# A change to a kernel

A Trainium2 kernel in raw Bass for eight cores. Each change is traced through the code before it is run; then its result is given, and at the end why.

## The inputs

From the reference program:

~~~python
kernel_name = 'mk_sandwich_d1_jaxref_2048_fb4429'
def setup_inputs(seed: int = 0):
    np.random.seed(seed)
    _w = jnp.asarray
    def _L0_attn_setup():
        import jax, jax.numpy as jnp
        import numpy as np
        DIM = 2048
        HEADS = 32
        WINDOW = 8
        B = 4
        N = 197
        def _local_mask(w, n):
            i = jnp.arange(n)[:, None]
            j = jnp.arange(n)[None, :]
            d = jnp.abs(i - j).astype(jnp.float32)
            in_win = (j >= i - w) & (j < i + w)
            return jnp.where(in_win, (w - d / 2.0) / w, 0.0)
        key = jax.random.key(seed)
        k1, k2, k3, k4 = jax.random.split(key, 4)
        x = jax.random.normal(k1, (B, N, DIM), dtype=jnp.float32)
        qkv_w = jax.random.normal(k2, (3 * DIM, DIM), dtype=jnp.float32) * 0.02
        proj_w = jax.random.normal(k3, (DIM, DIM), dtype=jnp.float32) * 0.02
        proj_b = jax.random.normal(k4, (DIM,), dtype=jnp.float32) * 0.02
        return {'x': x, 'qkv_w': qkv_w, 'proj_w': proj_w, 'proj_b': proj_b}
    _L0_attn_in = _L0_attn_setup()
    def _L0_ffn_setup():
        import jax, jax.numpy as jnp
        import numpy as np
        D_IN = 2048
        D_OUT = 2048
        EPS = 1e-05
        key = jax.random.key(seed)
        k_x, k_w = jax.random.split(key)
        x = jax.random.normal(k_x, (8, 2048, D_IN), dtype=jnp.float32)
        weight = jax.random.normal(k_w, (D_OUT, D_IN), dtype=jnp.float32)
        gamma = jnp.ones((D_OUT,), dtype=jnp.float32)
        beta = jnp.zeros((D_OUT,), dtype=jnp.float32)
        ln_weight = jnp.ones((D_IN,), dtype=jnp.float32)
        ln_bias = jnp.zeros((D_IN,), dtype=jnp.float32)
        return {'x': x, 'weight': weight, 'gamma': gamma, 'beta': beta, 'ln_weight': ln_weight, 'ln_bias': ln_bias}
    _L0_ffn_in = _L0_ffn_setup()
    _d = {
        "L0_attn_x": _L0_attn_in["x"],
        "L0_attn_qkv_w": _L0_attn_in["qkv_w"],
        "L0_attn_proj_w": _L0_attn_in["proj_w"],
        "L0_attn_proj_b": _L0_attn_in["proj_b"],
        "L0_ffn_weight": _L0_ffn_in["weight"],
        "L0_ffn_gamma": _L0_ffn_in["gamma"],
        "L0_ffn_beta": _L0_ffn_in["beta"],
        "L0_ffn_ln_weight": _L0_ffn_in["ln_weight"],
        "L0_ffn_ln_bias": _L0_ffn_in["ln_bias"],
    }
    _x0 = _d["L0_attn_x"]
    _d["L0_attn_x"] = jax.random.normal(jax.random.fold_in(jax.random.key(seed), 1), (1, 8192, 2048), dtype=_x0.dtype)
    del _x0
    return _d
~~~

## The kernel

This version passes the check below. Parts that the changes do not touch are left out, as marked.

~~~python
import numpy as np
import ml_dtypes
import concourse.bass as bass
import concourse.mybir as mybir
# ... lines 5 to 10 stand in the diff
D = 2048
HD = 64
NCORES = 8
OWN = 1024
HALO = 8
NT = 8
TOK = 1152
KWIN = 144
TOKQ = 1056
SW = NT * 2 * KWIN
NEG = -1.0e30
EPS = 1e-5
SEQ = 8192
NB = 512
HALFW = 8 * NB
FULLW = 16 * NB
class Count:
    def __init__(self, nc, name):
        self.sem = nc.alloc_semaphore(name)
        self.n = 0
    def on(self, inst):
        self.n += 1
        inst.then_inc(self.sem, 1)
        return self.n
def build_program():
    nc = bass.Bass("TRN2", target_bir_lowering=False)
    x_hbm = nc.dram_tensor("x_shard", [OWN + 2 * HALO, D], F32, kind="ExternalInput").ap()
# ... lines 38 to 40 left out
    ffn_wt = nc.dram_tensor("ffn_wt", [D, D], F32, kind="ExternalInput").ap()
    bias_bc = nc.dram_tensor("bias_bc", [3, 128, D], F32, kind="ExternalInput").ap()
    lnwb_bc = nc.dram_tensor("lnwb_bc", [2, 128, D], BF16, kind="ExternalInput").ap()
    masks = nc.dram_tensor("masks", [2, 128, SW], BF16, kind="ExternalInput").ap()
    ident_in = nc.dram_tensor("ident", [128, 128], BF16, kind="ExternalInput").ap()
    y_hbm = nc.dram_tensor("y_scratch", [OWN, D], F32, kind="Internal").ap()
    sc_scr = nc.dram_tensor("sc_scr", [1], F32, kind="Internal").ap()
    out_hbm = nc.dram_tensor("out", [OWN, D], F32, kind="ExternalOutput").ap()
    def sem(name):
        return nc.alloc_semaphore(name)
    def wblock(w, ng, hh):
        return w.rearrange("(k pp) o -> pp k o", pp=128)[:, hh * 8:(hh + 1) * 8, ng * NB:(ng + 1) * NB]
    ident = nc.alloc_sbuf_tensor("identb", [128, 128], BF16)
    stats = nc.alloc_sbuf_tensor("stats", [128, 80], F32)
    scalev = nc.alloc_sbuf_tensor("scalev", [128, 1], F32)
    nhalf = nc.alloc_sbuf_tensor("nhalf", [128, 1], F32)
    accD = nc.alloc_sbuf_tensor("accD", [128, 32], F32)
    def st(par, i):
        return stats[:, par * 8 + i:par * 8 + i + 1]
    ident_in_sem = sem("ident_in")
    zeroed = sem("zeroed")
    def vec_stats(v, own, pars, sums, sq_done, sq_base, var_ready):
        last = 0
        for par, source in zip(pars, sums):
            last = own.on(v.reduce_sum(st(par, 0), source, axis=AX.X))
        v.wait_ge(own.sem, last)
        for par in pars:
            last = own.on(v.tensor_scalar(st(par, 2), st(par, 0), 1.0 / D, None, ALU.mult))
        v.wait_ge(own.sem, last)
        for par in pars:
            own.on(v.tensor_mul(st(par, 3), st(par, 2), st(par, 2)))
        for i, par in enumerate(pars):
            v.wait_ge(sq_done, sq_base + i + 1)
            last = own.on(v.tensor_scalar(st(par, 4), st(par, 1), 1.0 / D, None, ALU.mult))
        v.wait_ge(own.sem, last)
        for par in pars:
            v.tensor_scalar(st(par, 4), st(par, 4), st(par, 3), EPS, ALU.subtract, ALU.add).then_inc(var_ready, 1)
    def act_rstd(s, own, pars, var_ready, var_base, rstd_ready):
        last = 0
        for i, par in enumerate(pars):
            s.wait_ge(var_ready, var_base + i + 1)
            last = own.on(s.activation(st(par, 3), st(par, 4), AF.Ln))
# ... lines 83 to 90 stand in the diff
                           nc.sbuf_tensor("VTOK", [128, 9 * D], BF16))
    QT, KT, VTOK = qt_cm.__enter__(), kt_cm.__enter__(), vt_cm.__enter__()
    with (
        nc.sbuf_tensor("xbuf", [128, 3 * D], F32) as xbuf,
        nc.sbuf_tensor("lnbf", [128, 3 * D], BF16) as lnbf,
        nc.sbuf_tensor("sqdump", [128, 3 * D], F32) as sqdump,
        nc.psum_tensor([128, 1024], BF16) as tpa0,
        nc.psum_tensor([128, 1024], BF16) as tpa1,
        nc.Block() as blk,
    ):
# ... lines 101 to 104 left out
        x_in = [sem(f"x_in{u}") for u in range(9)]
        halo_zero = sem("halo_zero")
        sq_done = sem("a_sq_done")
        var_ready = sem("a_var_ready")
        rstd_ready = sem("a_rstd_ready")
        applied = sem("a_applied")
        half_tr = sem("a_half_transposed")
        ev_v = sem("a_evacuated_v")
        ev_s = sem("a_evacuated_s")
        v_own = Count(nc, "a_v_own")
        s_own = Count(nc, "a_s_own")
# ... lines 116 to 121 left out
        def evac(u, half):
            src = tpa[half][:].rearrange("p (k c) -> p k c", c=128)
            return [(lnT3[:, half * 8:(half + 1) * 8, do:do + wd], src[:, :, so:so + wd]) for so, do, wd in pieces(u)]
        @blk.gpsimd
        def _(g):
            g.memset(lnT3[:, :, 1040:TOK], 0.0).then_inc(zeroed, 1)
            g.memset(nhalf[:], -0.5).then_inc(zeroed, 1)
            g.memset(xbuf[:, 0:D], 0.0).then_inc(halo_zero, 1)
        @blk.sync
        def _(q):
            q.dma_start(out=ident[:], in_=ident_in).then_inc(ident_in_sem, 16)
            q.wait_ge(halo_zero, 1)
            q.dma_start(out=xbuf[0:8, 0:D], in_=x_hbm[0:8, :]).then_inc(x_in[0], 16)
            q.dma_start(out=xbuf[64:72, 0:D], in_=x_hbm[OWN + HALO:OWN + 2 * HALO, :]).then_inc(x_in[0], 16)
            for u in range(1, 9):
                if prev_in_slot[u] is not None:
                    q.wait_ge(applied, prev_in_slot[u] + 1)
                    q.wait_ge(sq_done, prev_in_slot[u] + 1)
                q.dma_start(out=xs(u), in_=x_hbm[HALO + 128 * (u - 1):HALO + 128 * u, :]).then_inc(x_in[u], 16)
        @blk.scalar
        def _(s):
            s.wait_ge(zeroed, 2)
            s.wait_ge(halo_zero, 1)
            for us in groups:
                for u in us:
                    s.wait_ge(x_in[u], 32 if u == 0 else 16)
                    s.activation(sqdump[:, slot_of[u] * D:(slot_of[u] + 1) * D], xs(u), AF.Square,
                                 accum_out=st(slot_of[u], 1)).then_inc(sq_done, 1)
                act_rstd(s, s_own, [slot_of[u] for u in us], var_ready, us[0], rstd_ready)
                for u in us:
                    s.wait_ge(half_tr, 2 * u + 2)
                    for dst, src in evac(u, 1):
                        last = s.copy(dst, src)
                    last.then_inc(ev_s, 1)
        @blk.vector
        def _(v):
            v.wait_ge(zeroed, 2)
            v.wait_ge(halo_zero, 1)
            for us in groups:
                for u in us:
                    v.wait_ge(x_in[u], 32 if u == 0 else 16)
                vec_stats(v, v_own, [slot_of[u] for u in us], [xs(u) for u in us], sq_done, us[0], var_ready)
                for u in us:
                    if prev_in_slot[u] is not None:
                        v.wait_ge(half_tr, 2 * prev_in_slot[u] + 2)
# ... lines 167 to 174 left out
        def _(t):
            t.wait_ge(ident_in_sem, 16)
            for u in range(9):
                t.wait_ge(applied, u + 1)
                for half in range(2):
                    if u:
                        t.wait_ge(ev_v if half == 0 else ev_s, u)
                    for k8 in range(8):
                        kc = half * 8 + k8
                        last = t.transpose(tpa[half][:, k8 * 128:(k8 + 1) * 128],
                                           ls(u)[:, kc * 128:(kc + 1) * 128], ident[:])
                    last.then_inc(half_tr, 1)
    with (
        nc.sbuf_tensor("wstage", [128, 2 * D], F32) as wstage,
        nc.sbuf_tensor("wbf", [128, 2 * D], BF16) as wbf,
        nc.psum_tensor([128, 512], F32) as qk0,
        nc.psum_tensor([128, 512], F32) as qk1,
        nc.psum_tensor([128, 512], F32) as qk2,
        nc.psum_tensor([128, 512], F32) as qk3,
        nc.psum_tensor([128, 512], F32) as qk4,
        nc.psum_tensor([128, 512], F32) as qk5,
# ... lines 196 to 198 left out
        w_in = [sem("qk_w_in0"), sem("qk_w_in1")]
        cast = sem("qk_cast")
        strip_mm = sem("qk_strip_mm")
        ev_v = sem("qk_evacuated_v")
        ev_s = sem("qk_evacuated_s")
# ... lines 204 to 210 left out
        def _(q):
            for m in range(32):
                if m >= 2:
                    q.wait_ge(cast, m - 1)
                q.dma_start(out=wstage[:, (m % 2) * D:(m % 2 + 1) * D],
                            in_=qk_strips[m].rearrange("p k c -> p (k c)")).then_inc(w_in[m % 2], 16)
        @blk.vector
        def _(v):
            for m in range(32):
                par = m % 2
                v.wait_ge(w_in[par], 16 * (m // 2 + 1))
                if m >= 2:
                    v.wait_ge(strip_mm, m - 1)
                v.tensor_copy(wbf[:, par * D:(par + 1) * D], wstage[:, par * D:(par + 1) * D]).then_inc(cast, 1)
                v.wait_ge(strip_mm, m + 1)
                for dst, src in strip(m)[0::2]:
                    last = v.tensor_copy(dst, src)
                last.then_inc(ev_v, 1)
        @blk.scalar
        def _(s):
            for m in range(32):
                s.wait_ge(strip_mm, m + 1)
                dst, src = strip(m)[1]
                s.copy(dst, src).then_inc(ev_s, 1)
# ... lines 235 to 257 left out
        w_in = [sem("v_w_in0"), sem("v_w_in1")]
        cast = sem("v_cast")
        tile_mm = sem("v_tile_mm")
        ev_v = sem("v_evacuated_v")
        ev_s = sem("v_evacuated_s")
# ... lines 263 to 266 left out
        def _(q):
            for i in range(8):
                if i >= 2:
                    q.wait_ge(cast, i - 1)
                q.dma_start(out=vstage[:, (i % 2) * HALFW:(i % 2 + 1) * HALFW],
                            in_=wblock(v_w, i // 2, i % 2)).then_inc(w_in[i % 2], 16)
# ... lines 273 to 286 left out
        def _(s):
            for ng in range(4):
                for vt in range(1, 9, 2):
                    s.wait_ge(tile_mm, 9 * ng + vt + 1)
                    dst, src = vtile(9 * ng + vt)
                    s.copy(dst, src).then_inc(ev_s, 1)
# ... lines 293 to 308 left out
    with (
# ... lines 310 to 317 left out
        nc.psum_tensor([128, 512], F32) as sp3,
        nc.psum_tensor([128, 1024], BF16) as tpc0,
        nc.psum_tensor([128, 1024], BF16) as tpc1,
        nc.psum_tensor([128, 512], F32) as oc0,
        nc.psum_tensor([128, 512], F32) as oc1,
        nc.Block() as blk,
    ):
# ... lines 325 to 341 left out
        v_own = Count(nc, "att_v_own")
# ... lines 343 to 353 left out
        def _(t):
            for k in range(18):
                if k >= 2:
# ... lines 357 to 370 left out
                    for g4 in range(4):
# ... lines 372 to 384 left out
                        last.then_inc(o_mm, 1)
# ... lines 386 to 396 left out
        def _(v):
            v.wait_ge(mask_in, 32)
            for k in range(17):
                if k >= 1:
                    ph = k - 1
                    v.wait_ge(biased, 8 * ph + 8)
                    v.reduce_max(negmx(ph), tap3(ph), axis=AX.X, negate=True).then_inc(maxed, 1)
                    v.wait_ge(exped, ph + 1)
                    done = v_own.on(v.reduce_sum(negmx(ph), tap3(ph), axis=AX.X))
                    v.wait_ge(v_own.sem, done)
                    v.reciprocal(rccol(ph), negmx(ph)).then_inc(recip, 1)
                if k < 16:
# ... lines 409 to 411 left out
                    for i, (h2, b) in enumerate(units):
# ... lines 413 to 416 left out
        @blk.gpsimd
        def _(g):
# ... lines 419 to 439 left out
        @blk.scalar
        def _(s):
            for k in range(18):
                if k >= 2:
                    ph = k - 2
                    for g4 in range(4):
# ... lines 446 to 449 left out
                        s.copy(ptbuf[:, g4 * 1024:g4 * 1024 + 512], tbanks[g4 % 2][:, 0:512])
                        s.copy(ptbuf[0:16, g4 * 1024 + 512:g4 * 1024 + 1024],
                               tbanks[g4 % 2][0:16, 512:1024]).then_inc(p_ev, 1)
                    for ob in range(2):
                        s.wait_ge(o_mm, 4 * ph + 2 + ob + 1)
                        s.copy(lnT[:, ph * TOK + 8 + ob * 512:ph * TOK + 8 + ob * 512 + 512],
                               obanks[ob][:]).then_inc(o_ev, 1)
                if 1 <= k <= 16:
                    ph = k - 1
                    s.wait_ge(shifted, ph + 1)
                    s.activation(tap(ph), tap(ph), AF.Exp).then_inc(exped, 1)
# ... lines 461 to 499 stand in the diff
                if i >= 2:
# ... lines 501 to 811 stand in the diff
               L0_ffn_weight, L0_ffn_gamma, L0_ffn_beta, L0_ffn_ln_weight,
               L0_ffn_ln_bias):
    bf = ml_dtypes.bfloat16
    x = np.ascontiguousarray(np.asarray(L0_attn_x, dtype=np.float32)[0])
    qkv_w = np.asarray(L0_attn_qkv_w, dtype=np.float32)
    W2 = np.ascontiguousarray(qkv_w[:4096].T)
    qk_strips = np.ascontiguousarray(
        W2.reshape(16, 128, 32, 128).transpose(2, 1, 0, 3))
    v_w = np.ascontiguousarray(qkv_w[4096:].T)
    proj_wt = np.ascontiguousarray(np.asarray(L0_attn_proj_w, np.float32).T)
    ffn_wt = np.ascontiguousarray(np.asarray(L0_ffn_weight, np.float32).T)
    bias_bc = np.ascontiguousarray(np.stack([
# ... lines 824 to 827 left out
    lnwb_bc = np.ascontiguousarray(np.stack([
# ... lines 829 to 831 left out
    ident = np.eye(128, dtype=bf)
    xp = np.zeros((SEQ + 2 * HALO, D), np.float32)
    xp[HALO:HALO + SEQ] = x
    x_shards = [np.ascontiguousarray(xp[c * OWN: c * OWN + OWN + 2 * HALO])
# ... lines 836 to 853 left out
    shared = {
        "qk_strips": qk_strips, "v_w": v_w, "proj_wt": proj_wt,
        "ffn_wt": ffn_wt, "bias_bc": bias_bc, "lnwb_bc": lnwb_bc,
        "ident": ident,
# ... lines 858 to 873 left out
~~~

## The check

Each version is built for the chip and then run in the instruction-level simulator with its race detector on. The run must end, and the outputs must be finite and agree with the reference within bounds. A version can fail by a data race, a semaphore race, a deadlock, NaN or inf, wrong values, a read of memory that it has not written, or a refusal by the build. The simulator fills memory that was never written with NaN and refuses most reads of bytes that still belong to an earlier tile. The race detector takes semaphore waits and drains, with what follows from them, as order. Queue order serves between TensorE's matmuls and transposes, except in the row-tile case below; on another engine it does not order a compute instruction's write after an earlier compute instruction's read, whatever the distance. It also counts as data races, when nothing orders them, two engines on one PSUM bank and 32-partition quadrant, reads included; two matmuls from different row tiles of one tiling mode into one bank and quadrant; and two Pool instructions in which different Q7 cores both read or both write the same 16 partitions, the cores being counted from each operand's start partition. A wait on an engine's compute instruction covers its earlier compute instructions. Most reads of SBUF or PSUM bytes last written under another tensor's name are refused, padding included.

## Change 1, to the kernel above

~~~diff
--- before.py
+++ after.py
@@ -5,6 +5,7 @@
 from concourse.bass_utils import run_bass_kernel_spmd
 F32 = mybir.dt.float32
 BF16 = mybir.dt.bfloat16
+FP8 = mybir.dt.float8e4
 AF = mybir.ActivationFunctionType
 ALU = mybir.AluOpType
 AX = mybir.AxisListType
@@ -83,8 +84,7 @@
         s.wait_ge(own.sem, last)
         for par in pars:
             s.activation(st(par, 5), st(par, 3), AF.Exp, scale=nhalf[:]).then_inc(rstd_ready, 1)
-    big_lnT = nc.sbuf_tensor("lnT", [128, 16 * TOK], BF16)
-    lnT = big_lnT.__enter__()
+    lnT = nc.alloc_sbuf_tensor("lnT", [128, 16 * TOK], BF16)
     lnT3 = lnT[:].rearrange("p (k c) -> p k c", c=TOK)
     qt_cm, kt_cm, vt_cm = (nc.sbuf_tensor("QT", [128, 16 * TOKQ], BF16),
                            nc.sbuf_tensor("KT", [128, 16 * TOKQ], BF16),
@@ -461,39 +461,101 @@
     vt_cm.__exit__(None, None, None)
     kt_cm.__exit__(None, None, None)
     qt_cm.__exit__(None, None, None)
+    LEAD = 3
+    SLOTS = 1 + (NT - LEAD) + NT
+    FFN0 = 1 + NT - LEAD
+    NBANK = 6
+    HS = 1024
+    Wp = nc.alloc_sbuf_tensor("Wp", [128, 16 * D], BF16)
+    wp_at = nc.sbuf_base - 16 * D * 2
+    Wf = nc.alloc_sbuf_tensor("Wf", [128, 16 * D], FP8)
+    wf_at = nc.sbuf_base - 16 * D
+    pwstage = nc.alloc_sbuf_tensor_at("pwstage", [128, 2 * HALFW], F32, offset=wf_at)
+    gam = nc.alloc_sbuf_tensor_at("gam", [128, D], F32, offset=wp_at)
+    bet = nc.alloc_sbuf_tensor_at("bet", [128, D], F32, offset=wp_at + 4 * D)
+    fbuf = nc.alloc_sbuf_tensor_at("fbuf", [128, 3 * D], F32, offset=wp_at + 8 * D)
+    ybuf = nc.alloc_sbuf_tensor_at("ybuf", [128, 2 * D], F32, offset=wp_at + 20 * D)
     with (
-        nc.sbuf_tensor("x1", [128, NT * D], F32) as x1,
+        nc.sbuf_tensor("abuf", [128, 4 * D], F32) as abuf,
+        nc.sbuf_tensor("xre", [128, D], F32) as xre,
+        nc.sbuf_tensor("fwstage", [128, 2 * HS], F32) as fwstage,
+        nc.sbuf_tensor("xnb", [128, 2 * D], BF16) as xnb,
         nc.sbuf_tensor("projb", [128, D], F32) as projb,
-        nc.sbuf_tensor("pwstage", [128, 2 * HALFW], F32) as pwstage,
-        nc.sbuf_tensor("pwbf", [128, 2 * FULLW], BF16) as pwbf,
-        nc.sbuf_tensor("xre", [128, 2 * D], F32) as xre,
-        nc.sbuf_tensor("sqdump2", [128, 2 * D], F32) as sqdump2,
-        nc.psum_tensor([128, 512], F32) as dp0,
-        nc.psum_tensor([128, 512], F32) as dp1,
+        nc.sbuf_tensor("lnw", [128, D], BF16) as lnw,
+        nc.sbuf_tensor("lnb", [128, D], BF16) as lnb,
+        nc.sbuf_tensor("amaxc", [128, 32], F32) as amaxc,
+        nc.sbuf_tensor("tst", [128, NT * 16], F32) as tst,
+        nc.sbuf_tensor("srow", [1, 1], F32) as srow,
+        nc.psum_tensor([128, NBANK * NB], F32) as mbank,
+        nc.psum_tensor([128, 1024], BF16) as tpe0,
+        nc.psum_tensor([128, 1024], BF16) as tpe1,
         nc.Block() as blk,
     ):
-        dbanks = [dp0, dp1]
-        projb_in = sem("projb_in")
+        tpe = [tpe0, tpe1]
+        lead = [("p", t_, ng) for ng in range(4) for t_ in range(LEAD)]
+        rest = [("p", t_, ng) for t_ in range(LEAD, NT) for ng in range(4)]
+        ffn = [("f", t_, ng) for t_ in range(NT) for ng in range(4)]
+        gidx = {g: i for i, g in enumerate(lead + rest + ffn)}
+        vec_in = [sem(f"vec_in{i}") for i in range(3)]
+        gb_in = [sem("gam_in"), sem("bet_in")]
         w_in = [sem("p_w_in0"), sem("p_w_in1")]
         cast = sem("p_cast")
-        tile_mm = sem("p_tile_mm")
-        ev = sem("p_evac")
-        xre_in = [sem("xre_in0"), sem("xre_in1")]
-        sq_done = sem("p_sq_done")
-        var_ready = sem("p_var_ready")
-        rstd_ready = sem("p_rstd_ready")
-        x1_done = sem("x1_done")
-        y_out = sem("y_out")
-        v_own = Count(nc, "p_v_own")
-        s_own = Count(nc, "p_s_own")
-        @blk.gpsimd
-        def _(g):
-            g.dma_start(out=projb[:], in_=bias_bc[0]).then_inc(projb_in, 16)
-            for t_ in range(NT):
-                g.wait_ge(x1_done, t_ + 1)
-                g.dma_start(out=y_hbm[128 * t_:128 * t_ + 128, :],
-                            in_=x1[:, t_ * D:(t_ + 1) * D]).then_inc(y_out, 16)
-            g.wait_ge(y_out, 16 * NT)
+        fw_in = [sem("f_w_in0"), sem("f_w_in1")]
+        signed = sem("f_signed")
+        amaxed = sem("f_amaxed")
+        group_mm = sem("t_group_mm")
+        evacd = sem("t_evacd")
+        x_in = sem("t_x_in")
+        a_sq = sem("t_a_sq")
+        a_var = sem("t_a_var")
+        a_rstd = sem("t_a_rstd")
+        y_made = sem("t_y_made")
+        y_out = sem("t_y_out")
+        y_sq = sem("t_y_sq")
+        y_var = sem("t_y_var")
+        y_rstd = sem("t_y_rstd")
+        xn_made = sem("t_xn_made")
+        half_tr = sem("t_half_transposed")
+        tev_v = sem("t_tr_evac_v")
+        tev_s = sem("t_tr_evac_s")
+        col_max = sem("t_col_max")
+        all_max = sem("t_all_max")
+        max_out = sem("t_max_out")
+        max_in = sem("t_max_in")
+        y_in = [sem("t_y_in0"), sem("t_y_in1")]
+        f_made = sem("t_f_made")
+        f_sq = sem("t_f_sq")
+        f_var = sem("t_f_var")
+        f_rstd = sem("t_f_rstd")
+        f_bias = sem("t_f_bias")
+        f_normed = sem("t_f_normed")
+        out_made = sem("t_out_made")
+        out_done = [sem(f"t_out_done{i}") for i in range(3)]
+        v_own = Count(nc, "t_v_own")
+        s_own = Count(nc, "t_s_own")
+        def sc(t_, i, n=1):
+            return tst[:, t_ * 16 + i:t_ * 16 + i + n]
+        def at(t_):
+            return abuf[:, (t_ % 4) * D:(t_ % 4 + 1) * D]
+        def xb(t_):
+            return xnb[:, (t_ % 2) * D:(t_ % 2 + 1) * D]
+        def ft(t_):
+            return fbuf[:, (t_ % 3) * D:(t_ % 3 + 1) * D]
+        def yt(t_):
+            return ybuf[:, (t_ % 2) * D:(t_ % 2 + 1) * D]
+        def bank(i):
+            return mbank[:, (i % NBANK) * NB:(i % NBANK + 1) * NB]
+        def halfT(t_, half):
+            return (lnT3[:, half * 8:(half + 1) * 8, 8 + 128 * t_:8 + 128 * t_ + 128],
+                    tpe[half][:].rearrange("p (k c) -> p k c", c=128))
+        def fw_strip(i):
+            return ffn_wt[(i // 2) * 128:(i // 2 + 1) * 128, (i % 2) * HS:(i % 2 + 1) * HS]
+        def fw_slot(i):
+            return fwstage[:, (i % 2) * HS:(i % 2 + 1) * HS]
+        def strips(s):
+            return range(7 * (s - 1), min(32, 7 * s)) if s >= 1 else range(0)
+        def job(j):
+            return 0 <= j < NT
         @blk.sync
         def _(q):
             for i in range(8):
@@ -501,311 +563,241 @@
                     q.wait_ge(cast, i - 1)
                 q.dma_start(out=pwstage[:, (i % 2) * HALFW:(i % 2 + 1) * HALFW],
                             in_=wblock(proj_wt, i // 2, i % 2)).then_inc(w_in[i % 2], 16)
-            for t_ in range(NT):
-                if t_ >= 2:
-                    q.wait_ge(x1_done, t_ - 1)
-                q.dma_start(out=xre[:, (t_ % 2) * D:(t_ % 2 + 1) * D],
-                            in_=x_hbm[HALO + 128 * t_:HALO + 128 * t_ + 128, :]).then_inc(xre_in[t_ % 2], 16)
-        @blk.tensor
-        def _(t):
-            for ng in range(4):
-                par = ng % 2
-                t.wait_ge(cast, 2 * ng + 2)
-                for t_ in range(NT):
-                    n = NT * ng + t_
-                    if n >= 2:
-                        t.wait_ge(ev, n - 1)
-                    for kc in range(16):
-                        last = t.matmul(dbanks[t_ % 2][:],
-                                        lnT[:, kc * TOK + 8 + 128 * t_:kc * TOK + 8 + 128 * t_ + 128],
-                                        pwbf[:, par * FULLW + kc * NB:par * FULLW + (kc + 1) * NB],
-                                        start=(kc == 0), stop=(kc == 15))
-                    last.then_inc(tile_mm, 1)
-        @blk.vector
-        def _(v):
-            v.wait_ge(projb_in, 16)
-            for ng in range(4):
-                if ng >= 2:
-                    v.wait_ge(tile_mm, NT * (ng - 1))
-                for hh in range(2):
-                    v.wait_ge(w_in[hh], 16 * (ng + 1))
-                    v.tensor_copy(pwbf[:, (ng % 2) * FULLW + hh * HALFW:(ng % 2) * FULLW + (hh + 1) * HALFW],
-                                  pwstage[:, hh * HALFW:(hh + 1) * HALFW]).then_inc(cast, 1)
-                for t_ in range(NT):
-                    v.wait_ge(tile_mm, NT * ng + t_ + 1)
-                    v.scalar_tensor_tensor(x1[:, t_ * D + ng * NB:t_ * D + (ng + 1) * NB],
-                                           dbanks[t_ % 2][:], 1.0, projb[:, ng * NB:(ng + 1) * NB],
-                                           ALU.mult, ALU.add,
-                                           accum_out=accD[:, t_ * 4 + ng:t_ * 4 + ng + 1]).then_inc(ev, 1)
-            v.wait_ge(ev, 4 * NT)
-            for t0 in range(0, NT, 2):
-                vec_stats(v, v_own, [0, 1], [accD[:, t_ * 4:t_ * 4 + 4] for t_ in (t0, t0 + 1)],
-                          sq_done, t0, var_ready)
-                for t_ in (t0, t0 + 1):
-                    par = t_ % 2
-                    xa = x1[:, t_ * D:(t_ + 1) * D]
-                    v.wait_ge(rstd_ready, t_ + 1)
-                    v_own.on(v.tensor_mul(st(par, 6), st(par, 2), st(par, 5)))
-                    v.wait_ge(xre_in[par], 16 * (t_ // 2 + 1))
-                    done = v_own.on(v.scalar_tensor_tensor(xa, xa, st(par, 5), xre[:, par * D:(par + 1) * D],
-                                                           ALU.mult, ALU.add))
-                    v.wait_ge(v_own.sem, done)
-                    v.tensor_scalar(xa, xa, st(par, 6), None, ALU.subtract).then_inc(x1_done, 1)
-        @blk.scalar
-        def _(s):
-            s.wait_ge(ev, 4 * NT)
-            for t0 in range(0, NT, 2):
-                for t_ in (t0, t0 + 1):
-                    s.activation(sqdump2[:, (t_ % 2) * D:(t_ % 2 + 1) * D], x1[:, t_ * D:(t_ + 1) * D], AF.Square,
-                                 accum_out=st(t_ % 2, 1)).then_inc(sq_done, 1)
-                act_rstd(s, s_own, [0, 1], var_ready, t0, rstd_ready)
-    big_lnT.__exit__(None, None, None)
-    with (
-        nc.sbuf_tensor("ybuf", [128, 2 * D], F32) as ybuf,
-        nc.sbuf_tensor("scr_e", [128, 2 * D], F32) as scr_e,
-        nc.sbuf_tensor("lnbf2", [128, 2 * D], BF16) as lnbf2,
-        nc.sbuf_tensor("xnT", [128, 16 * 1024], BF16) as xnT,
-        nc.sbuf_tensor("ffnstage", [128, NT * D], BF16) as ffnstage,
-        nc.sbuf_tensor("fwstage", [128, 2 * HALFW], F32) as fwstage,
-        nc.sbuf_tensor("fwbf", [128, 2 * FULLW], BF16) as fwbf,
-        nc.sbuf_tensor("gam", [128, D], F32) as gam,
-        nc.sbuf_tensor("bet", [128, D], F32) as bet,
-        nc.sbuf_tensor("lnw", [128, D], BF16) as lnw,
-        nc.sbuf_tensor("lnb", [128, D], BF16) as lnb,
-        nc.sbuf_tensor("amaxc", [128, 16], F32) as amaxc,
-        nc.sbuf_tensor("srow", [1, 1], F32) as srow,
-        nc.psum_tensor([128, 1024], BF16) as tpe0,
-        nc.psum_tensor([128, 1024], BF16) as tpe1,
-        nc.psum_tensor([128, 512], F32) as ep0,
-        nc.psum_tensor([128, 512], F32) as ep1,
-        nc.Block() as blk,
-    ):
-        tpe = [tpe0, tpe1]
-        ebanks = [ep0, ep1]
-        vec_in = [sem(f"vec_in{i}") for i in range(4)]
-        w_in = [sem("f_w_in0"), sem("f_w_in1")]
-        signed = sem("f_signed")
-        amaxed = sem("f_amaxed")
-        y_in = [sem("y_in0"), sem("y_in1")]
-        sq_done = sem("f_sq_done")
-        var_ready = sem("f_var_ready")
-        rstd_ready = sem("f_rstd_ready")
-        ln2_done = sem("f_ln2_done")
-        ln3_done = sem("f_ln3_done")
-        lnw_done = sem("f_lnw_done")
-        aff_done = sem("f_aff_done")
-        half_tr = sem("f_half_transposed")
-        ev_v = sem("f_evacuated_v")
-        ev_s = sem("f_evacuated_s")
-        tile_mm = sem("f_tile_mm")
-        out_v = sem("f_out_v")
-        out_s = sem("f_out_s")
-        col_max = sem("f_col_max")
-        all_max = sem("f_all_max")
-        max_out = sem("f_max_out")
-        max_in = sem("f_max_in")
-        gam_done = sem("f_gam_done")
-        bet_done = sem("f_bet_done")
-        f_done = sem("f_done")
-        out_dma = [sem("out_dma0"), sem("out_dma1")]
-        v_own = Count(nc, "f_v_own")
-        s_own = Count(nc, "f_s_own")
-        def yb(t_):
-            return ybuf[:, (t_ % 2) * D:(t_ % 2 + 1) * D]
-        def sc(t_):
-            return scr_e[:, (t_ % 2) * D:(t_ % 2 + 1) * D]
-        def lb(t_):
-            return lnbf2[:, (t_ % 2) * D:(t_ % 2 + 1) * D]
-        def halfT(t_, half):
-            return (xnT[:].rearrange("p (k c) -> p k c", c=1024)[:, half * 8:(half + 1) * 8, 128 * t_:128 * t_ + 128],
-                    tpe[half][:].rearrange("p (k c) -> p k c", c=128))
-        def ffn_tile(n):
-            ng, t_ = divmod(n, NT)
-            return ffnstage[:, t_ * D + ng * NB:t_ * D + (ng + 1) * NB], ebanks[t_ % 2][:]
-        @blk.sync
-        def _(q):
-            def weights(ng):
-                for hh in range(2):
-                    if ng:
-                        q.wait_ge(signed, 2 * (ng - 1) + hh + 1)
-                        q.wait_ge(amaxed, 2 * (ng - 1) + hh + 1)
-                    q.dma_start(out=fwstage[:, hh * HALFW:(hh + 1) * HALFW],
-                                in_=wblock(ffn_wt, ng, hh)).then_inc(w_in[hh], 16)
-            weights(0)
-            for t_ in range(NT):
-                if t_ >= 2:
-                    q.wait_ge(ln2_done, t_ - 1)
-                q.dma_start(out=yb(t_), in_=y_hbm[128 * t_:128 * t_ + 128, :]).then_inc(y_in[t_ % 2], 16)
-            for ng in range(1, 4):
-                weights(ng)
+            for i in range(32):
+                if i >= 2:
+                    q.wait_ge(signed, i - 1)
+                    q.wait_ge(amaxed, i - 1)
+                q.dma_start(out=fw_slot(i), in_=fw_strip(i)).then_inc(fw_in[i % 2], 16)
             q.wait_ge(all_max, 1)
             q.dma_start(out=sc_scr[None, :], in_=srow[:]).then_inc(max_out, 16)
             q.wait_ge(max_out, 16)
             q.dma_start(out=scalev[:], in_=sc_scr[None, :].to_broadcast((128, 1))).then_inc(max_in, 16)
-            q.wait_ge(ln2_done, NT)
+            q.wait_ge(group_mm, gidx[("p", NT - 1, 3)] + 1)
+            q.dma_start(out=gam[:], in_=bias_bc[1]).then_inc(gb_in[0], 16)
+            q.dma_start(out=bet[:], in_=bias_bc[2]).then_inc(gb_in[1], 16)
             for t_ in range(NT):
+                q.wait_ge(y_out, 16 * (t_ + 1))
                 if t_ >= 2:
-                    q.wait_ge(f_done, t_ - 1)
-                q.dma_start(out=yb(t_), in_=y_hbm[128 * t_:128 * t_ + 128, :]).then_inc(y_in[t_ % 2], 16)
+                    q.wait_ge(out_made, t_ - 1)
+                q.dma_start(out=yt(t_), in_=y_hbm[128 * t_:128 * t_ + 128, :]).then_inc(y_in[t_ % 2], 16)
         @blk.gpsimd
         def _(g):
-            for i, (dst, src) in enumerate(((gam, bias_bc[1]), (bet, bias_bc[2]), (lnw, lnwb_bc[0]), (lnb, lnwb_bc[1]))):
+            for i, (dst, src) in enumerate(((projb, bias_bc[0]), (lnw, lnwb_bc[0]), (lnb, lnwb_bc[1]))):
                 g.dma_start(out=dst[:], in_=src).then_inc(vec_in[i], 16)
-            g.wait_ge(vec_in[2], 16)
-            for t_ in range(NT):
-                g.wait_ge(ln3_done, t_ + 1)
-                g.tensor_mul(sc(t_), sc(t_), lnw[:]).then_inc(lnw_done, 1)
-            g.wait_ge(col_max, 1)
-            g.tensor_reduce(srow[0:1, :], stats[:, 7:8], axis=AX.C, op=ALU.max).then_inc(all_max, 1)
-            g.wait_ge(vec_in[1], 16)
-            for t0 in range(0, NT, 2):
-                for t_ in (t0, t0 + 1):
-                    g.wait_ge(gam_done, t_ + 1)
-                    g.tensor_add(sc(t_), sc(t_), bet[:]).then_inc(bet_done, 1)
-                for t_ in (t0, t0 + 1):
-                    g.wait_ge(f_done, t_ + 1)
-                    g.dma_start(out=out_hbm[128 * t_:128 * t_ + 128, :], in_=sc(t_)).then_inc(out_dma[t_ % 2], 16)
-            g.wait_ge(out_dma[0], 16 * (NT // 2))
-            g.wait_ge(out_dma[1], 16 * (NT // 2))
+            g.dma_start(out=xre[:], in_=x_hbm[HALO:HALO + 128, :]).then_inc(x_in, 16)
+            for s_ in range(1, SLOTS + 1):
+                if s_ == FFN0:
+                    g.wait_ge(col_max, 1)
+                    g.tensor_reduce(srow[0:1, :], stats[:, 7:8], axis=AX.C, op=ALU.max).then_inc(all_max, 1)
+                j = s_ - 1
+                if job(j):
+                    g.wait_ge(y_made, j + 1)
+                    if j:
+                        g.wait_ge(y_out, 16 * j)
+                    g.dma_start(out=y_hbm[128 * j:128 * j + 128, :], in_=at(j)).then_inc(y_out, 16)
+                    if j + 1 < NT:
+                        g.dma_start(out=xre[:], in_=x_hbm[HALO + 128 * (j + 1):HALO + 128 * (j + 2), :]).then_inc(x_in, 16)
+                u = s_ - FFN0 - 1
+                if job(u):
+                    g.wait_ge(out_made, u + 1)
+                    g.dma_start(out=out_hbm[128 * u:128 * u + 128, :], in_=ft(u)).then_inc(out_done[u % 3], 16)
+            for i in range(3):
+                g.wait_ge(out_done[i], 16 * len(range(i, NT, 3)))
         @blk.tensor
         def _(t):
-            def ffn(ng, t_):
-                n = NT * ng + t_
-                if n >= 2:
-                    t.wait_ge(out_v if t_ % 2 == 0 else out_s, n // 2)
+            def group(stage, t_, ng):
+                i = gidx[(stage, t_, ng)]
+                if i >= NBANK:
+                    t.wait_ge(evacd, i - NBANK + 1)
+                w = Wp if stage == "p" else Wf
                 for kc in range(16):
-                    last = t.matmul(ebanks[t_ % 2][:],
-                                    xnT[:, kc * 1024 + 128 * t_:kc * 1024 + 128 * t_ + 128],
-                                    fwbf[:, (ng % 2) * FULLW + kc * NB:(ng % 2) * FULLW + (kc + 1) * NB],
+                    rhs = (w[:, (ng * 16 + kc) * NB:(ng * 16 + kc + 1) * NB] if stage == "p"
+                           else w[:, kc * D + ng * NB:kc * D + (ng + 1) * NB])
+                    last = t.matmul(bank(i), lnT[:, kc * TOK + 8 + 128 * t_:kc * TOK + 8 + 128 * t_ + 128], rhs,
                                     start=(kc == 0), stop=(kc == 15))
-                last.then_inc(tile_mm, 1)
-            for t0 in range(0, NT, 2):
-                for t_ in (t0, t0 + 1):
-                    t.wait_ge(aff_done, t_ + 1)
-                    for half in range(2):
-                        if t_:
-                            t.wait_ge(ev_v if half == 0 else ev_s, t_)
-                        for k8 in range(8):
-                            kc = half * 8 + k8
-                            last = t.transpose(tpe[half][:, k8 * 128:(k8 + 1) * 128],
-                                               lb(t_)[:, kc * 128:(kc + 1) * 128], ident[:])
-                        last.then_inc(half_tr, 1)
-                t.wait_ge(signed, 2)
-                t.wait_ge(ev_v, t0 + 2)
-                t.wait_ge(ev_s, t0 + 2)
-                ffn(0, t0)
-                ffn(0, t0 + 1)
-            for ng in range(1, 4):
-                t.wait_ge(signed, 2 * ng + 2)
-                for t_ in range(NT):
-                    ffn(ng, t_)
+                last.then_inc(group_mm, 1)
+            for ng in range(4):
+                t.wait_ge(cast, 2 * ng + 2)
+                for t_ in range(LEAD):
+                    group("p", t_, ng)
+            for s_ in range(1, SLOTS):
+                stage, t_ = ("p", s_ - 1 + LEAD) if s_ < FFN0 else ("f", s_ - FFN0)
+                if s_ == FFN0:
+                    t.wait_ge(signed, 32)
+                if stage == "f":
+                    t.wait_ge(tev_v, t_ + 1)
+                    t.wait_ge(tev_s, t_ + 1)
+                for ng in range(4):
+                    group(stage, t_, ng)
+                    j = s_ - 2
+                    if ng == 2 and job(j):
+                        t.wait_ge(xn_made, j + 1)
+                        for half in range(2):
+                            if j:
+                                t.wait_ge(tev_v if half == 0 else tev_s, j)
+                            for k8 in range(8):
+                                kc = half * 8 + k8
+                                last = t.transpose(tpe[half][:, k8 * 128:(k8 + 1) * 128],
+                                                   xb(j)[:, kc * 128:(kc + 1) * 128], ident[:])
+                            last.then_inc(half_tr, 1)
         @blk.scalar
         def _(s):
-            def sign(ng):
-                if ng >= 2:
-                    s.wait_ge(tile_mm, NT * (ng - 1))
-                for hh in range(2):
-                    s.wait_ge(w_in[hh], 16 * (ng + 1))
-                    s.activation(fwbf[:, (ng % 2) * FULLW + hh * HALFW:(ng % 2) * FULLW + (hh + 1) * HALFW],
-                                 fwstage[:, hh * HALFW:(hh + 1) * HALFW], AF.Sign).then_inc(signed, 1)
-            def keep(ng, t_):
-                s.wait_ge(tile_mm, NT * ng + t_ + 1)
-                dst, src = ffn_tile(NT * ng + t_)
-                s.copy(dst, src).then_inc(out_s, 1)
-            sign(0)
-            for t0 in range(0, NT, 2):
-                for t_ in (t0, t0 + 1):
-                    s.wait_ge(y_in[t_ % 2], 16 * (t_ // 2 + 1))
-                    if t_ >= 2:
-                        s.wait_ge(half_tr, 2 * (t_ - 2) + 2)
-                    s.activation(lb(t_), yb(t_), AF.Square, accum_out=st(t_ % 2, 1)).then_inc(sq_done, 1)
-                act_rstd(s, s_own, [0, 1], var_ready, 2 * t0, rstd_ready)
-                for t_ in (t0, t0 + 1):
-                    s.wait_ge(ln2_done, t_ + 1)
-                    s.activation(lb(t_), sc(t_), AF.Square, accum_out=st(t_ % 2, 1)).then_inc(sq_done, 1)
-                act_rstd(s, s_own, [0, 1], var_ready, 2 * t0 + 2, rstd_ready)
-                for t_ in (t0, t0 + 1):
-                    s.wait_ge(half_tr, 2 * t_ + 2)
-                    dst, src = halfT(t_, 1)
-                    s.copy(dst, src).then_inc(ev_s, 1)
-                keep(0, t0 + 1)
-            for ng in range(1, 4):
-                sign(ng)
-                for t_ in range(1, NT, 2):
-                    keep(ng, t_)
-            for t0 in range(0, NT, 2):
-                for t_ in (t0, t0 + 1):
-                    s.wait_ge(bet_done, t_ + 1)
-                    s.activation(lb(t_), sc(t_), AF.Square, accum_out=st(t_ % 2, 1)).then_inc(sq_done, 1)
-                act_rstd(s, s_own, [0, 1], var_ready, 2 * NT + t0, rstd_ready)
+            for i in range(8):
+                s.wait_ge(w_in[i % 2], 16 * (i // 2 + 1))
+                s.copy(Wp[:, i * HALFW:(i + 1) * HALFW],
+                       pwstage[:, (i % 2) * HALFW:(i % 2 + 1) * HALFW]).then_inc(cast, 1)
+            s.wait_ge(cast, 8)
+            for s_ in range(1, SLOTS + 1):
+                todo = list(strips(s_))
+                def sign(n):
+                    for _ in range(min(n, len(todo))):
+                        i = todo.pop(0)
+                        s.wait_ge(fw_in[i % 2], 16 * (i // 2 + 1))
+                        s.activation(Wf[:, i * HS:(i + 1) * HS], fw_slot(i), AF.Sign, saturate=False).then_inc(signed, 1)
+                j, u = s_ - 1, s_ - FFN0 - 1
+                if job(j):
+                    s.wait_ge(evacd, gidx[("p", j, 3)] + 1)
+                    if j >= 2:
+                        s.wait_ge(half_tr, 2 * (j - 2) + 2)
+                    s.activation(xb(j), at(j), AF.Square, accum_out=sc(j, 4)).then_inc(a_sq, 1)
+                sign(2)
+                if job(u):
+                    s.wait_ge(f_made, u + 1)
+                    if job(j):
+                        s.wait_ge(a_sq, j + 1)
+                    elif u == 2:
+                        s.wait_ge(half_tr, 2 * NT - 2)
+                    elif u == 3:
+                        s.wait_ge(half_tr, 2 * NT)
+                    else:
+                        s.wait_ge(f_sq, u - 1)
+                    s.activation(xb(u), ft(u), AF.Square, accum_out=sc(u, 14)).then_inc(f_sq, 1)
+                if job(j):
+                    s.wait_ge(a_var, j + 1)
+                    done = s_own.on(s.activation(sc(j, 7), sc(j, 6), AF.Ln, bias=EPS))
+                    s.wait_ge(s_own.sem, done)
+                    s.activation(sc(j, 7), sc(j, 7), AF.Exp, scale=-0.5).then_inc(a_rstd, 1)
+                if job(u):
+                    s.wait_ge(f_var, u + 1)
+                    done = s_own.on(s.activation(sc(u, 14), sc(u, 14), AF.Ln, bias=EPS))
+                    s.wait_ge(s_own.sem, done)
+                    s.activation(sc(u, 14), sc(u, 14), AF.Exp, scale=-0.5).then_inc(f_rstd, 1)
+                sign(2)
+                if job(u):
+                    s.wait_ge(f_bias, u + 1)
+                    s.activation(ft(u), ft(u), AF.Identity, bias=sc(u, 15), scale=sc(u, 14)).then_inc(f_normed, 1)
+                if job(s_ - 2):
+                    s.wait_ge(half_tr, 2 * (s_ - 2) + 2)
+                    dst, src = halfT(s_ - 2, 1)
+                    s.copy(dst, src).then_inc(tev_s, 1)
+                if job(j):
+                    s.wait_ge(y_made, j + 1)
+                    s.wait_ge(a_sq, j + 1)
+                    if job(u):
+                        s.wait_ge(f_sq, u + 1)
+                    s.activation(xb(j), at(j), AF.Square, accum_out=sc(j, 10)).then_inc(y_sq, 1)
+                    s.wait_ge(y_var, j + 1)
+                    done = s_own.on(s.activation(sc(j, 12), sc(j, 12), AF.Ln, scale=1.0 + EPS, bias=EPS * EPS))
+                    s.wait_ge(s_own.sem, done)
+                    s.activation(sc(j, 12), sc(j, 12), AF.Exp, scale=-0.5).then_inc(y_rstd, 1)
+                sign(3)
         @blk.vector
         def _(v):
-            def amax(ng):
-                for hh in range(2):
-                    v.wait_ge(w_in[hh], 16 * (ng + 1))
-                    v.reduce_max(amaxc[:, 2 * ng + hh:2 * ng + hh + 1], fwstage[:, hh * HALFW:(hh + 1) * HALFW],
-                                 axis=AX.X, apply_absolute_value=True).then_inc(amaxed, 1)
-            def keep(ng, t_):
-                v.wait_ge(tile_mm, NT * ng + t_ + 1)
-                dst, src = ffn_tile(NT * ng + t_)
-                v.tensor_copy(dst, src).then_inc(out_v, 1)
-            amax(0)
-            for t0 in range(0, NT, 2):
-                ts = (t0, t0 + 1)
-                for t_ in ts:
-                    v.wait_ge(y_in[t_ % 2], 16 * (t_ // 2 + 1))
-                vec_stats(v, v_own, [0, 1], [yb(t_) for t_ in ts], sq_done, 2 * t0, var_ready)
-                for t_ in ts:
-                    v.wait_ge(rstd_ready, 2 * t0 + t_ % 2 + 1)
-                    if t_ >= 2:
-                        v.wait_ge(lnw_done, t_ - 1)
-                    v.tensor_scalar(sc(t_), yb(t_), st(t_ % 2, 2), st(t_ % 2, 5),
-                                    ALU.subtract, ALU.mult).then_inc(ln2_done, 1)
-                v.wait_ge(ln2_done, t0 + 2)
-                vec_stats(v, v_own, [0, 1], [sc(t_) for t_ in ts], sq_done, 2 * t0 + 2, var_ready)
-                for t_ in ts:
-                    v.wait_ge(rstd_ready, 2 * t0 + 2 + t_ % 2 + 1)
-                    v.tensor_scalar(sc(t_), sc(t_), st(t_ % 2, 2), st(t_ % 2, 5),
-                                    ALU.subtract, ALU.mult).then_inc(ln3_done, 1)
-                v.wait_ge(vec_in[3], 16)
-                for t_ in ts:
-                    v.wait_ge(lnw_done, t_ + 1)
-                    v.tensor_add(lb(t_), sc(t_), lnb[:]).then_inc(aff_done, 1)
-                for t_ in ts:
-                    v.wait_ge(half_tr, 2 * t_ + 1)
-                    dst, src = halfT(t_, 0)
-                    v.tensor_copy(dst, src).then_inc(ev_v, 1)
-                keep(0, t0)
-            for ng in range(1, 4):
-                amax(ng)
-                if ng == 3:
-                    v.wait_ge(amaxed, 8)
-                    v.reduce_max(stats[:, 7:8], amaxc[:, 0:8], axis=AX.X).then_inc(col_max, 1)
+            def then(inst):
+                v.wait_ge(v_own.sem, v_own.on(inst))
+            def evac(t_, ng):
+                v.wait_ge(group_mm, gidx[("p", t_, ng)] + 1)
+                v.scalar_tensor_tensor(at(t_)[:, ng * NB:(ng + 1) * NB], bank(gidx[("p", t_, ng)]), 1.0,
+                                       projb[:, ng * NB:(ng + 1) * NB], ALU.mult, ALU.add,
+                                       accum_out=sc(t_, ng)).then_inc(evacd, 1)
+            def evac_ffn(t_, ng):
+                if ng == 0 and t_ >= 3:
+                    v.wait_ge(out_done[t_ % 3], 16 * (t_ // 3))
+                v.wait_ge(group_mm, gidx[("f", t_, ng)] + 1)
+                v.tensor_mul(ft(t_)[:, ng * NB:(ng + 1) * NB], bank(gidx[("f", t_, ng)]),
+                             gam[:, ng * NB:(ng + 1) * NB]).then_inc(evacd, 1)
+            def stats_of(total, squares, mean, var, sq_sem, n, var_sem):
+                then(v.tensor_scalar(mean, total, 1.0 / D, None, ALU.mult))
+                then(v.tensor_mul(total, mean, mean))
+                v.wait_ge(sq_sem, n)
+                v.tensor_scalar(var, squares, 1.0 / D, total, ALU.mult, ALU.subtract).then_inc(var_sem, 1)
+            for ng in range(4):
+                if ng == 0:
+                    v.wait_ge(vec_in[0], 16)
+                for t_ in range(LEAD):
+                    evac(t_, ng)
+            v.wait_ge(vec_in[1], 16)
+            v.wait_ge(vec_in[2], 16)
+            for s_ in range(1, SLOTS + 1):
+                j, c, u, p = s_ - 1, s_ - 2, s_ - FFN0, s_ - FFN0 - 1
+                todo = list(strips(s_))
+                def amax(n):
+                    for _ in range(min(n, len(todo))):
+                        i = todo.pop(0)
+                        v.wait_ge(fw_in[i % 2], 16 * (i // 2 + 1))
+                        v.reduce_max(amaxc[:, i:i + 1], fw_slot(i), axis=AX.X,
+                                     apply_absolute_value=True).then_inc(amaxed, 1)
+                def take(ng):
+                    if s_ < FFN0:
+                        evac(s_ - 1 + LEAD, ng)
+                    elif s_ < SLOTS:
+                        evac_ffn(u, ng)
+                if s_ == FFN0:
+                    v.wait_ge(amaxed, 32)
+                    v.reduce_max(stats[:, 7:8], amaxc[:, 0:32], axis=AX.X).then_inc(col_max, 1)
+                if job(c):
+                    v.wait_ge(y_out, 16 * (c + 1))
+                    v.wait_ge(y_sq, c + 1)
+                    then(v.scalar_tensor_tensor(at(c), at(c), sc(c, 11), lnw[:], ALU.subtract, ALU.mult))
+                    v.wait_ge(y_rstd, c + 1)
+                    if c >= 2:
+                        v.wait_ge(half_tr, 2 * (c - 2) + 2)
+                    v.scalar_tensor_tensor(xb(c), at(c), sc(c, 12), lnb[:], ALU.mult, ALU.add).then_inc(xn_made, 1)
+                if s_ == FFN0:
                     v.wait_ge(max_in, 16)
-                    v.wait_ge(vec_in[0], 16)
-                    gs = v_own.on(v.tensor_scalar(gam[:], gam[:], scalev[:], None, ALU.mult))
-                for t_ in range(0, NT, 2):
-                    keep(ng, t_)
-            v.wait_ge(v_own.sem, gs)
-            v.wait_ge(out_v, 4 * NT // 2)
-            v.wait_ge(out_s, 4 * NT // 2)
-            for t0 in range(0, NT, 2):
-                ts = (t0, t0 + 1)
-                for t_ in ts:
-                    if t_ >= 2:
-                        v.wait_ge(out_dma[t_ % 2], 16 * (t_ // 2))
-                    v.tensor_mul(sc(t_), ffnstage[:, t_ * D:(t_ + 1) * D], gam[:]).then_inc(gam_done, 1)
-                for t_ in ts:
-                    v.wait_ge(bet_done, t_ + 1)
-                vec_stats(v, v_own, [0, 1], [sc(t_) for t_ in ts], sq_done, 2 * NT + t0, var_ready)
-                for t_ in ts:
-                    par = t_ % 2
-                    v.wait_ge(rstd_ready, 2 * NT + t_ + 1)
-                    v_own.on(v.tensor_mul(st(par, 6), st(par, 2), st(par, 5)))
-                    v.wait_ge(y_in[par], 16 * (NT // 2 + t_ // 2 + 1))
-                    done = v_own.on(v.scalar_tensor_tensor(sc(t_), sc(t_), st(par, 5), yb(t_), ALU.mult, ALU.add))
-                    v.wait_ge(v_own.sem, done)
-                    v.tensor_scalar(sc(t_), sc(t_), st(par, 6), None, ALU.subtract).then_inc(f_done, 1)
+                    v.wait_ge(gb_in[0], 16)
+                    then(v.tensor_scalar(gam[:], gam[:], scalev[:], None, ALU.mult))
+                    v.wait_ge(gb_in[1], 16)
+                if job(j):
+                    v.wait_ge(evacd, gidx[("p", j, 3)] + 1)
+                    then(v.reduce_sum(sc(j, 9), sc(j, 0, 4), axis=AX.X))
+                    stats_of(sc(j, 9), sc(j, 4), sc(j, 5), sc(j, 6), a_sq, j + 1, a_var)
+                amax(2)
+                take(0)
+                if job(p):
+                    v.wait_ge(f_made, p + 1)
+                    stats_of(sc(p, 13), sc(p, 14), sc(p, 15), sc(p, 14), f_sq, p + 1, f_var)
+                if job(j):
+                    v.wait_ge(a_rstd, j + 1)
+                    v.tensor_mul(sc(j, 8), sc(j, 5), sc(j, 7))
+                    v.wait_ge(x_in, 16 * (j + 1))
+                    v.wait_ge(a_sq, j + 1)
+                    v.scalar_tensor_tensor(at(j), at(j), sc(j, 7), xre[:], ALU.mult, ALU.add,
+                                           accum_out=sc(j, 9)).then_inc(y_made, 1)
+                if job(p):
+                    v.wait_ge(f_rstd, p + 1)
+                    then(v.tensor_mul(sc(p, 15), sc(p, 15), sc(p, 14)))
+                    v.tensor_scalar(sc(p, 15), sc(p, 15), sc(p, 8), -1.0, ALU.add, ALU.mult).then_inc(f_bias, 1)
+                take(1)
+                amax(2)
+                take(2)
+                if job(c):
+                    v.wait_ge(half_tr, 2 * c + 1)
+                    dst, src = halfT(c, 0)
+                    v.tensor_copy(dst, src).then_inc(tev_v, 1)
+                if job(j):
+                    v.wait_ge(y_made, j + 1)
+                    stats_of(sc(j, 9), sc(j, 10), sc(j, 11), sc(j, 12), y_sq, j + 1, y_var)
+                if job(p):
+                    v.wait_ge(y_in[p % 2], 16 * (p // 2 + 1))
+                    v.wait_ge(f_normed, p + 1)
+                    v.tensor_add(ft(p), ft(p), yt(p)).then_inc(out_made, 1)
+                amax(3)
+                take(3)
+                if job(u):
+                    v.wait_ge(evacd, gidx[("f", u, 3)] + 1)
+                    v.scalar_tensor_tensor(ft(u), ft(u), 1.0, bet[:], ALU.mult, ALU.add,
+                                           accum_out=sc(u, 13)).then_inc(f_made, 1)
     return nc
 _NC_CACHE = {}
 def _host_prep(L0_attn_x, L0_attn_qkv_w, L0_attn_proj_w, L0_attn_proj_b,
~~~

### Trace

1. The diff, hunk by hunk.
 - FP8 name added.
 - `lnT` becomes a permanent allocation.
 - New constants (LEAD 3, SLOTS 14, FFN0 6, NBANK 6). `Wp` bf16 and `Wf` fp8, with `pwstage` laid over `Wf` and `gam`, `bet`, `fbuf`, `ybuf` laid over `Wp`.
 - The last two blocks become one, with 6 banks in `mbank`, two transpose banks, four `abuf` slots, `tst`, and new semaphores.
 - All five queues are rewritten. The LayerNorm algebra changes.

2. Space, in bytes per partition.
 - Permanent small tensors: 256+320+32+32+128 = 768, with padding. lnT 36864, Wp 65536, Wf 32768.
 - Block: abuf 32768, xre 8192, fwstage 8192, xnb 8192, projb 8192, lnw and lnb 8192, amaxc 128, tst 512, srow 32.
 - Total 210336. The Trainium skill's SBUF page gives about 208 KiB usable, 212992. The removed block came to 209664, so growth is 672. It fits.
 - PSUM: 6 + 2 = 8 banks.

3. Do the overlays stay inside their hosts? pwstage is 2·4096·4 = 32768, exactly Wf. Over Wp: gam 0–8192, bet –16384, fbuf –40960, ybuf –57344, below 65536. Each alias is written under its own name before it is read: gam and bet by DMA, fbuf by `evac_ffn`, ybuf by DMA. Wf is written by Sign after `s.wait_ge(cast, 8)`, which covers every read of pwstage. The gam and bet DMAs follow `q.wait_ge(group_mm, gidx[("p", NT - 1, 3)] + 1)`, that is 32, so all reads of Wp are over. The vector writes fbuf only after `gb_in`, which follows that same wait.

4. Weight layouts. Wp block i = 2ng+hh holds k rows of 512, so the offset is (16ng+kc)·512, as `group` reads it. Wf strip i is row block i//2, column half i%2, at i·1024 = kc·2048 + half·1024. It matches. Sign gives ±1 or 0, exact in fp8. A bf16 stationary operand against an fp8 moving one: the Trainium skill states no ban on the mix.

5. Banks. gidx: lead 0–11, rest 12–31, ffn 32–63. Group i waits `evacd` ≥ i−5, so group 6 waits for 1 and group 63 for 58, which is evacuation of index i−6 in the same bank. The vector evacuates in gidx order: lead ng outer, then one tile per slot. Matmul and reader never share a bank.

6. abuf reuse, slot 2: `take(0)` writes at(4) = at(0). Earlier accesses are the y DMA (`y_out` ≥ 16 waited), the scalar squares (`y_sq` ≥ 1 waited), and the vector's own read for xb(0). Is that last write-after-read ordered? Between them stands `then(v.reduce_sum(sc(j, 9)...))` for j=1, whose wait covers earlier vector instructions. The last such take is in slot 5, j=4, also covered.

7. xnb parity. In slot s, j = s−1 and u = s−7 have equal parity, so the FFN square dumps into the same half as job j. `a_sq` j+1 is waited before it, and `f_sq` u+1 before the y square. The a square waits `half_tr` 2(j−2)+2.
 - Slot 9: u=2, half 0, last read by the transposes of job 6; `half_tr` 14 covers it.
 - Slot 10: u=3, job 7, 16 covers it.
 - u=4 waits `f_sq` 3, the square of u=2. Closed.

8. lnT reuse. Tile c is overwritten in slot c+2 by evacuated transposes. Its projection groups finished earlier: c=0 in the lead, c=3 in slot 1, c=7 in slot 5. `half_tr` comes after them on TensorE. FFN tile t waits `tev_v` and `tev_s` t+1. tpe halves wait `tev_v` or `tev_s` j before reuse.

9. Statistics cells. `stats_of` leaves mean² in sc(j,9), and the y pass then writes its sum there by `accum_out`. Can this write pass the read by the variance op? That op increments `a_var`, the scalar answers with `a_rstd`, and the vector waits it first. For f, sc 14 goes squares, variance, rstd across `f_sq`, `f_var`, `f_rstd`. The in-place Identity on ft(u) waits `f_bias`, behind the completed square.

10. Algebra. at(j) becomes a·rstd + x without −mean·rstd, a constant per row. The next normalization cancels it, and sc(p,8) holds mean·rstd. The final bias is −(mean_f·rstd_f + sc8), which removes it from the y read back. Two nested norms give 1/sqrt((1+eps)v + eps²), exactly `scale=1.0 + EPS, bias=EPS * EPS`. lnw is applied before the scale and lnb after. Correct.

11. DMA counts. y_out has one transfer in flight through `g.wait_ge(y_out, 16 * j)`; x_in j+1 is issued after y_made j+1. `fw_in` strip i waits signed and amaxed i−1, so strip i−2 is consumed. y_in t waits out_made t−1. out_done slots receive 3, 3, 2 transfers, the final waits agree, and ft(3) waits 16 before it is rewritten.

12. Deadlock, slot 1: the scalar squares, then signs strips 0, 1. The vector does its stats, amax 0, 1, take(0), then waits `a_rstd`. Strips 2, 3 need counts up to 2, already met. The scalar's strips 4–6 interleave with the vector's amax(3), neither waiting for a later slot. Slots hold 7, 7, 7, 7, 4 strips, so `signed` reaches 32 in slot 5, before the PE's wait in slot 6.
 - Slot 6: `col_max` comes first on the vector, and the reduce first on gpsimd; sync then sends scalev, gam, bet. No cycle.
 - Slot 7: the scalar needs f_made 1 from the end of vector slot 6. The vector reaches `f_sq` after `a_var`, which the scalar waits later. PE transposes wait xn_made 6, made at the start of vector slot 7.
 - Slot 14: only p=7 runs; PE ended at 13.

13. Operands. `bias=EPS` is an immediate where the earlier code added eps on the vector. The Trainium skill's ScalarE page allows scale and bias as immediates or per-partition pointers. Whether the builder takes any float there is not shown. `saturate=False` likewise depends on the builder's signature. `tensor_scalar` with one immediate and one pointer has its form in the old vec_stats. The reduce on gpsimd reads SBUF only.

14. Weighing: no race, count or overlay fault was found. The riskiest new access is the vector's rewrite of at(0) in slot 2, closed by the `then(v.reduce_sum(...))` wait together with `y_out` and `y_sq`. What remains is a build refusal over the float bias or the mixed matmul, which no printed line supports. The forecast is a pass.

Verdict before the run: it passes the check (chance of passing: 77 in 100).

### Result

The version passed the check. It also gave the right result on a Trainium2 chip.

## Why change 1 passed

A near version failed with a data race:

~~~text
RaceCondition: Single-core race (core 0)
READ(tst) without proper synchronization with prior op WRITE(tst) which is DVE instruction #676, but this READ is only synchronized with DVE instructions through #675.
Prior Instruction I-8147 : DVE TensorScalarPtr out=[dt.float32@fbuf_5952_set:[[6144, 128], [1, 2048]], dt.float32@tst_set+61:[[128, 128], [1, 1]]] in=[dt.float32@fbuf_5952_set:[[6144, 128], [1, 2048]], 1, dt.float32@bet_5951_set:[[2048, 128], [1, 2048]]] op0=AluOpType.mult reverse0=False op1=AluOpType.add reverse1=False apply_transpose=False is_tensor_scalar_addr=False is_scalar_tensor_tensor=True is_tensor_tensor_scan=False negate_second_output=False  update:S[t_f_made]++1
[cut]
~~~

From that version to this one:

~~~diff
--- before.py
+++ after.py
@@ -766,4 +766,5 @@
                 take(0)
                 if job(p):
+                    v.wait_ge(f_made, p + 1)
                     stats_of(sc(p, 13), sc(p, 14), sc(p, 15), sc(p, 14), f_sq, p + 1, f_var)
                 if job(j):
~~~

The version holds because every new reuse has a real wait. The place that the near version shows to break is the statistic `sc(u, 13)`. The vector writes it by `accum_out` in the last instruction of slot s, and the same engine reads it in slot s+1 through `stats_of(sc(p, 13), ...)`. The line that orders the pair is `v.wait_ge(f_made, p + 1)`.

The near version lacks only that wait. Its message names the write `tst_set+61`, which is 3·16+13, so tile 3 in column 13. The read is ordered only through #675, one short of the writer #676. Tiles 0 to 2 are read in slots 7 to 9, where a `then(...)` for `job(j)` or `job(c)` comes before the read and covers the earlier write. In slot 10, j = 9 and c = 8 are no jobs. `take(0)` there waits on `out_done` and `group_mm`, neither of which shows tile 3's write complete. Tile 3 is therefore the first exposed.

The rule is stated by the message and by the VectorE page of the Trainium skill: the DRAIN does not make a same-engine read-after-write safe. The near version on a chip: not run.

The trace in hindsight. The forecast was right. The pass rests on the bank, overlay and counting work of steps 3, 5 to 8, 11 and 12. Step 9 followed sc 9 and sc 14 but never asked who orders the write of sc 13 before its read, and step 14 named at(0) in slot 2 as the riskiest access instead. Steps 13 and 14 left open the float bias, `saturate=False` and the mixed bf16 and fp8 matmul; the build and the chip run settle all three.

To carry over. When a software-pipelined loop carries an `accum_out` value into the next slot on VectorE, check its wait in the tail slots too, where the other stages' waits that covered it no longer run.
